# A change to a kernel

A Trainium2 kernel in raw Bass. Each change is traced through the code before it is run; then its result is given, and at the end why.

## The inputs

From the reference program:

~~~python
kernel_name = 'mk_conv_attn_hybrid_d4_conv_nhwc256_r2_5c16b1'
~~~

The reference program's inputs, by name, type and shape:

~~~text
x: float32 [1, 32, 32, 128]
L0_conv_qkv_w: float32 [384, 128]
L0_conv_qkv_b: float32 [384]
L0_conv_proj_w: float32 [128, 128]
L0_conv_proj_b: float32 [128]
L0_conv_rpb: float32 [8, 13, 13]
L1_conv_wq_proj: float32 [128, 128]
L1_conv_bq_proj: float32 [128]
L1_conv_wk_proj: float32 [128, 128]
L1_conv_bk_proj: float32 [128]
L1_conv_wv_proj: float32 [128, 128]
L1_conv_bv_proj: float32 [128]
L1_conv_wq_a: float32 [128, 128]
L1_conv_bq_a: float32 [128]
L1_conv_wk_a: float32 [128, 128]
L1_conv_bk_a: float32 [128]
L1_conv_wv_a: float32 [128, 128]
L1_conv_bv_a: float32 [128]
L1_conv_wo_a: float32 [128, 128]
L1_conv_bo_a: float32 [128]
L1_conv_conv_w: float32 [5, 5, 128, 128]
L1_conv_conv_b: float32 [128]
L1_conv_ln1_g: float32 [128]
L1_conv_ln1_b: float32 [128]
L1_conv_ln2_g: float32 [128]
L1_conv_ln2_b: float32 [128]
L2_attn_Wqkv: float32 [128, 384]
L2_attn_Wproj: float32 [128, 128]
L2_attn_bproj: float32 [128]
L2_ffn_Wr: float32 [128, 8]
L2_ffn_br: float32 [8]
L2_ffn_ln_g: float32 [8, 128]
L2_ffn_ln_b: float32 [8, 128]
L2_ffn_W1: float32 [8, 128, 512]
L2_ffn_b1: float32 [8, 512]
L2_ffn_W2: float32 [8, 512, 128]
L2_ffn_b2: float32 [8, 128]
L3_attn_W_q: float32 [128, 64]
L3_attn_W_k: float32 [128, 64]
L3_attn_W_v: float32 [128, 64]
L3_attn_W_o: float32 [64, 128]
L3_attn_b_o: float32 [128]
L3_ffn_gate_w: float32 [128, 8]
L3_ffn_gate_b: float32 [8]
L3_ffn_w1: float32 [8, 128, 512]
L3_ffn_b1: float32 [8, 512]
L3_ffn_w2: float32 [8, 512, 128]
L3_ffn_b2: float32 [8, 128]
~~~

## The kernel

This version passes the check below. Parts that the changes do not touch are left out, as marked.

~~~python
from contextlib import ExitStack
import concourse.bass as bass
from concourse import mybir
P = 128
IMG = 32
T = IMG * IMG // P
N = T * P
HALF = 512
F32 = mybir.dt.float32
F32R = mybir.dt.float32r
U32 = mybir.dt.uint32
U8 = mybir.dt.uint8
# ... lines 13 to 52 left out
COMBINE = [(i, k) for part in range(2) for i in range(2) for k in range(SC // 2 * part, SC // 2 * (part + 1))]
def by_act(m, every):
    return (m % every == every - 1) if every > 0 else (m % -every != -every - 1)
def act_copies(n, every):
    return n // every if every > 0 else n - n // -every
VEC = {}
for _name, _cols in (("n0_q_b", 4), ("n0_k_b", 4), ("n1_q_b", 4), ("n1_k_b", 4), ("L0_conv_proj_b", 1),
                     ("L1_conv_bq_proj", 1), ("L1_conv_bk_proj", 1), ("L1_conv_bv_proj", 1),
                     ("L1_conv_conv_b", 1), ("L2_ffn_ln_g", E), ("L2_ffn_ln_b", E), ("L2_ffn_b1", E * FC),
                     ("L3_ffn_b1", E * FC), ("L3_ffn_b2", E)):
    VEC[_name] = (sum(c for _, c in VEC.values()), _cols)
NVEC = sum(c for _, c in VEC.values())
ROWVEC = ["L0_conv_v_b", "L1_conv_bv_a", "L1_conv_bo_a", "L1_conv_ln1_g", "L1_conv_ln1_b", "L1_conv_ln2_g",
          "L1_conv_ln2_b", "L2_attn_bproj", "L3_attn_b_o"]
NROW = len(ROWVEC) * P + 2 * E
PASSES = ((0, 0), (0, 1), (1, 0))
NORMS = ["ln1", "ln2", "na", "nb", "nn", "nc", "nd"]
def norm_groups(name):
    return ((0, 4), (4, 7), (7, 8)) if name in ("ln1", "ln2", "na") else ((0, 4), (4, 8))
def norm_group(name, t):
    return [t < t1 for _, t1 in norm_groups(name)].index(True)
KINDS = {
    "turned_ps": [("x1t_ps", 2), ("n1t_ps", 2), ("gt_ps", 2), ("nb_tps", 2),
                  ("nd_tps", 2)],
    "product_ps": [("kv_ps", 2), ("conv_ps", 2)],
    "values_ps": [("n0_v_ps", 3), ("l1_v_ps", 2)],
    "act_copied": [("fold_turned", 2), ("fold_made", 1), ("kv_high", 2), ("kvpad_ready", 2), ("gT_ready", 2),
                   ("nb_T", 2), ("nd_T", 2)],
# ... lines 81 to 87 stand in the diff
    "values_turned_ps": [("n0_vt", T), ("n1_vt", T)],
    "values_copied": [("n0_vc", T), ("n1_vc", T)],
    "queries_split": [("n0_qm", T), ("n1_qm", T), ("n2_qm", T)],
    "scores_ps": [("n0_s", HEADS), ("n1_s", HEADS), ("n2_s", T), ("n3_s", T)],
    "scores_read": [("n0_sr", HEADS)],
    "row_maxima": [("n1_nmx", HEADS), ("n2_nmx", T), ("n3_nmx", T)],
    "probabilities": [("n0_p", HEADS), ("n1_p", HEADS), ("n2_p", T * NH4), ("n3_p", 2 * T)],
    "turned_p_ps": [("n0_pt", HEADS), ("n2_pt", T)],
    "turned_p_act": [("n0_pta", act_copies(HEADS, N0_ACT)), ("n2_pta", T)],
    "turned_p_dve": [("n0_ptd", HEADS - act_copies(HEADS, N0_ACT))],
    "with_values_ps": [("n0_pv", HEADS // 4), ("n1_pv", HEADS // 4), ("n2_pv", T), ("n3_pv", 2 * T)],
    "output": [("n0_o", T), ("n1_o", T), ("n2_o", T)],
    "turned_output_ps": [("n0_ot", T), ("n1_ot", T), ("n2_ot", T)],
    "turned_output": [("n0_oT", T), ("n1_oT", T), ("n2_oT", T), ("n3_oT", 4)],
    "projected_ps": [("n0_proj", T), ("n1_proj", T), ("n2_proj", T), ("n3_proj", T)],
    "residual_added": [("n0_add", T), ("n1_add", T), ("n2_add", T), ("n3_add", T)],
}
for _kind, _count in (("lg_ps", 2), ("lg", 1), ("ex", 1)):
    KINDS["expert_" + _kind] = [(f"m2_{_kind}", 2), (f"m3_{_kind}", _count)]
for _kind, _first, _second in (("fc1", NT, 2 * E), ("fc2", NT, E), ("h", FC * NT, FC * E), ("y", NT, E)):
    KINDS["expert_" + _kind] = [("m2_" + _kind, _first), ("m3_" + _kind, _second)]
KINDS["constants"] = [("rpb_zero", 1), ("gavg_ready", 1), ("shift_ready", 1), ("ident_ready", 2), ("rmask_ready", 1),
                      ("islow_ready", 1)]
KINDS["late_constants"] = [("w3_sums", 1), ("tables_ready", 1)]
KINDS["gathered"] = [("m3_gathered", T), ("slotrow_ps", 1)]
KINDS["hot_made"] = [("m3_hot_ready", T), ("m3_xg_dve", 1)]
KINDS["slots_made"] = [("m3_before", 2), ("m3_slot", 1)]
KINDS["n3_prepared"] = [("places_ready", 3), ("w3_twice", 1), ("n3_ones", 1), ("n3_k_high", 2)]
# ... lines 116 to 120 left out
for _group in (("ln1", "nb", "nc", "nd"), ("ln2", "nn")):
# ... lines 122 to 137 left out
def build(nc, A, out):
    with ExitStack() as ctx:
# ... lines 140 to 145 left out
        def S(name):
            name = PLACE.get(name, (name, 0))[0]
            if name not in sems:
                sems[name] = ctx.enter_context(nc.semaphore(name))
            return sems[name]
        def at(name, k):
            return S(name), PLACE.get(name, (name, 0))[1] + k
# ... lines 153 to 203 left out
        bK = tabs[:, 2 * N:3 * N].rearrange("p (t c) -> p t c", t=T)
# ... lines 205 to 208 left out
        nT = sb("nT", [P, N])
# ... lines 210 to 217 left out
        aK = sb("aK", [P, T, P])
# ... lines 219 to 247 left out
        shift_by = sb("shift_by", [P, 2, 4])
        st = sb("st", [P, 3, T, 6])
        mv = sb("mv", [P, 3, T, 2])
# ... lines 251 to 255 left out
        rstd = sb("rstd", [P, 3, T])
# ... lines 257 to 268 left out
        before = sb("before", [P, T, E])
# ... lines 270 to 282 left out
        xpart = qr
# ... lines 284 to 386 left out
        def _(sp):
# ... lines 388 to 429 left out
            for i in range(2):
                sp.wait_ge(*at(f"y_ready_{i}", 1))
                sp.dma_start(out_v[:, 4 * i:4 * i + 4, :], aK[:, 4 * i:4 * i + 4, :]).then_inc(S("y_out"), 16)
            sp.wait_ge(*at("y_out", 2 * 16))
        @block.gpsimd
        def _(pool):
# ... lines 436 to 466 left out
            def token_root(name, i):
                k = NORMS.index(name) % 3
                t0, t1 = norm_groups(name)[i]
                root(name, i, ve[:, k, t0:t1], rstd[:, k, t0:t1], t1 - t0)
            def token_roots(name):
                token_root(name, 0)
                token_root(name, 1)
# ... lines 474 to 523 left out
            def split_stacks(name):
                for t in range(T):
                    if t == 0:
                        pool.wait_ge(*at(f"{name}_st", 16))
                    if name == "n1" and t == T - 1:
                        token_root("ln1", 0)
# ... lines 530 to 539 left out
                    if name == "n1":
                        if t == 0:
                            pool.wait_ge(*at("kvpad_ready", 2))
                            pool.tensor_tensor(kv_low, kvpad.rearrange("p r w -> p (r w)"), kv_high[:, :].bitcast(F32),
                                               ALU.subtract).then_inc(S("kv_low"), 1)
# ... lines 545 to 556 left out
            def add_bias(i):
                v = aK[:, 4 * i:4 * i + 4, :]
# ... lines 559 to 595 left out
            pool.tensor_tensor(convw_low[:, :, :], convw[:, :, :], convw_high[:, :, :].bitcast(F32),
                               ALU.subtract).then_inc(S("conv_w_low"), 1)
            pool.wait_ge(*at("n0_sr", HEADS))
            pool.memset(kvpad[:, :, :], 0.0).then_inc(S("kvpad_zero"), 1)
            pool.wait_ge(*at("kvpad_zero", 1))
# ... lines 601 to 604 left out
            token_root("ln2", 0)
# ... lines 606 to 608 left out
            token_root("na", 0)
            add_bias(0)
            token_root("ln1", 1)
# ... lines 612 to 614 left out
            token_root("ln2", 1)
            token_root("ln1", 2)
            split_heads(3)
            token_root("ln2", 2)
            token_root("na", 1)
            token_root("na", 2)
# ... lines 621 to 631 left out
            def shifted_root(name, i):
                token_root(name, 0)
                k = NORMS.index(name) % 3
                link(pool.tensor_tensor(shift_by[:, i, :], mv[:, k, 0:4, 0], rstd[:, k, 0:4], ALU.mult))
                pool.tensor_scalar(shift_by[:, i, :], shift_by[:, i, :], -1.0, None, ALU.mult).then_inc(S("m2_shift"), 1)
# ... lines 637 to 659 left out
                        pool.indirect_dma_start(out=y_back[:, r, t, :], out_offset=None, in_=y_dram[h],
                                                in_offset=bass.IndirectOffsetOnAxis(ap=back_of[:, r, t:t + 1], axis=0),
                                                bounds_check=TH * P - 1, oob_is_err=False).then_inc(S(f"y_back_{t // 2}"), 16)
            for j in range(NT):
                rows_in(j)
                if j == 2:
                    token_root("nb", 1)
                if j == 5:
                    token_root("nn", 1)
            rows_back(0)
            count(places, [[1, SLOTS]], 0).then_inc(S("places_ready"), 1)
            count(placecol, [[P, SC]], 1).then_inc(S("places_ready"), 1)
            count(placeoff, [[CAP, E]], 0).then_inc(S("places_ready"), 1)
            pool.wait_ge(*at("places_ready", 3))
            pool.wait_ge(*at("late_in", 16))
            copy(w3qk[:, :, :, :], w3q[:, 0:2, :].unsqueeze(2).broadcast_to([P, 2, 2, U])).then_inc(S("w3_twice"), 1)
            pool.wait_ge(*at("w3_twice", 1))
            link(pool.memset(q_low[U:P, :].bitcast(F32), 0.0))
            link(pool.memset(k_high[U:P, :].bitcast(F32), 0.0))
            pool.memset(k_high[U:U + 1, :].bitcast(F32), 1.0).then_inc(S("n3_ones"), 1)
            pool.wait_ge(*at("n3_ones", 1))
            rows_back(1)
            token_roots("nc")
            for t in range(0, T, 4):
                v = aK[:, t:t + 4, :]
                pool.wait_ge(*at("nc_norm", t + 4))
                link(pool.tensor_tensor(v, v, row("L3_attn_b_o").unsqueeze(1).broadcast_to([P, 4, P]), ALU.add))
                pool.tensor_tensor(v, v, bK[:, t:t + 4, :], ALU.add).then_inc(S("xb3_ready"), 1)
            for i in range(2):
# ... lines 689 to 699 stand in the diff
            pool.tensor_tensor(aK[:, 0:4, :], aK[:, 0:4, :], cK[:, 0:4, :], ALU.add).then_inc(S("y_ready_0"), 1)
        @block.scalar
        def _(act):
            def evac2(dst, banks, ready, done, bias=None):
                for i in range(2):
                    act.wait_ge(*at(ready, i + 1))
                    if bias is None:
                        ins = act.activation(halves(dst)[i], ps[:, banks[i], :], ACT.Copy)
                    else:
                        ins = act.activation(halves(dst)[i], ps[:, banks[i], :], ACT.Identity, bias=bias)
                    ins.then_inc(S(done), 1)
            def turned_half(dst, bank, ready, done, i, rows=P):
                act.wait_ge(*at(ready, i + 1))
                act.activation(halves(dst)[i][0:rows], ps[0:rows, bank + i, :], ACT.Copy).then_inc(S(done), 1)
            def stack_highs(name, layer):
                for u in range(16):
                    act.wait_ge(*at(f"{name}_st_ps", u + 1))
                    if u >= 4:
                        act.wait_ge(*at(f"{name}_st", u - 3))
                    k, a = u // 4, 1 - u % 2
                    low = a + layer * a
                    act.activation(pT[:, u % 4, :].bitcast(F32R), ps[:, u % 4, :], ACT.Identity,
                                   bias=lowbias[:, layer, a, k:k + 1], scale=islow[:, low:low + 1]).then_inc(S(f"{name}_xh"), 1)
            act.wait_ge(*at("islow_ready", 1))
            act.wait_ge(*at("low_bias", 2))
            stack_highs("n0", 0)
            def evac_pT(name, m, w):
                act.wait_ge(*at(f"{name}_pt", m + 1))
                if m >= 8:
                    act.wait_ge(*at(f"{name}_pv", (m - 8) // 4 + 1))
                act.activation(pT[:, m % 8, 0:w], ps[:, 4 + m % 2, 0:w], ACT.Copy).then_inc(S(f"{name}_pta"), 1)
            def o_copy(name, t, bank, rows=P):
                act.wait_ge(*at(f"{name}_ot", t + 1))
                act.activation(oT[0:rows, P * t:P * t + P], ps[0:rows, bank, 0:P], ACT.Copy).then_inc(S(f"{name}_oT"), 1)
            def output_steps(name, s):
                t, r = divmod(s - O_COPY, NH8)
                if r == 0 and 0 <= t < T:
                    act.wait_ge(*at(f"{name}_pv", 2 * t + 2))
                    act.activation(vsb[:, :, :], ps[:, 6 + t % 2, 0:2 * P].rearrange("p (a n) -> p a n", a=2),
                                   ACT.Copy).then_inc(S(f"{name}_vc"), 1)
# ... lines 740 to 743 left out
            act.activation(w_turned, ps[:, 3, 0:3 * P].rearrange("p (a c) -> p a c", a=3), ACT.Copy).then_inc(S("fold_turned"), 1)
            act.activation(b_turned[:, :, :], ps[:, 3, 3 * P:3 * P + 8].rearrange("p (a k) -> p a k", a=2),
                           ACT.Copy).then_inc(S("fold_turned"), 1)
            act.wait_ge(*at("fold_ps", 2))
            act.activation(w_fold, ps[:, 3, :].rearrange("p (a c) -> p a c", a=4), ACT.Copy).then_inc(S("fold_made"), 1)
            act.wait_ge(*at("conv_in", 16))
            act.activation(convw_high[:, :, :], convw[:, :, :], ACT.Copy).then_inc(S("conv_w_high"), 1)
            for s in range(HEADS + N0_V + 17):
                n = s - N0_EXP
                if 0 <= n < HEADS:
# ... lines 754 to 756 left out
                    act.activation(v, v, ACT.Exp, bias=nmx[:, t, h:h + 1], scale=-1.0).then_inc(S("n0_p"), 1)
# ... lines 758 to 763 left out
            act.wait_ge(*at("kvpad_zero", 1))
            for dst, done in ((kv_high[:, :].rearrange("p (r w) -> p r w", w=IMG + 4), "kv_high"), (kvpad, "kvpad_ready")):
                for i in range(2):
                    act.wait_ge(*at("kv_ps", i + 1))
                    act.activation(dst[:, 2 + 16 * i:18 + 16 * i, 2:2 + IMG], ps[:, 6 + i, :].rearrange("p (r w) -> p r w", w=IMG),
                                   ACT.Identity, bias=b_kv[:, :]).then_inc(S(done), 1)
            def conv_out(i):
                act.wait_ge(*at("conv_ps", i + 1))
                act.activation(halves(eT)[i], ps[:, 3, :], ACT.Identity, bias=col("L1_conv_conv_b")).then_inc(S("gT_ready"), 1)
            def maxima_rows(f):
                act.wait_ge(*at("n1_mr", f + 1))
                dst = q1[f // 2 % Q_COPIES][Q3:Q3 + 4, 4 * (f % 2):4 * (f % 2) + 4, :].rearrange("p (g a) n -> p g a n", a=2)
                for a in range(2):
                    act.activation(dst[:, :, a, :], ps[Q3:Q3 + 4, 2, 0:P].unsqueeze(1).broadcast_to([4, 2, P]), ACT.Copy,
                                   scale=parity[Q3:Q3 + 4, a:a + 1]).then_inc(S("n1_row"), 1)
            def n2_turned(i, bank):
                act.wait_ge(*at("na_tps", i + 1))
                act.activation(halves(nT)[i], ps[:, bank, :], ACT.Copy).then_inc(S("na_T"), 1)
            def n2_keys(i):
                act.wait_ge(*at("n2_k_ps", i + 1))
                act.activation(halves(bT)[i], ps[:, (4, 3)[i], :], ACT.Copy).then_inc(S("n2_k"), 1)
            def n2_values(i):
# ... lines 786 to 788 left out
                act.activation(vaug4[:, 4 * i:4 * i + 4, :, 0:HD4], ps[:, (5, 0)[i], :].rearrange("p (t h d) -> p t h d", t=4, h=NH4),
                               ACT.Copy).then_inc(S("n2_v"), 1)
# ... lines 791 to 809 left out
            def n2_exp(t):
# ... lines 811 to 813 left out
                for h in range(NH4):
                    act.activation(pS[:, t % 4, P * h:P * h + P], ps[:, t % 2, P * h:P * h + P], ACT.Exp,
                                   bias=nmx[:, t, h:h + 1]).then_inc(S("n2_p"), 1)
            def n2_turned_p(t):
# ... lines 818 to 820 left out
                act.activation(pT[:, t % 4, :], ps[:, 2 + t % 2, :], ACT.Copy).then_inc(S("n2_pta"), 1)
# ... lines 822 to 824 left out
            def m2_turned(i):
                act.wait_ge(*at("nb_tps", i + 1))
                act.activation(halves(oT)[i], ps[:, 7 - i, :], ACT.Copy).then_inc(S("nb_T"), 1)
            def n2_output(t):
                act.wait_ge(*at("n2_ot", t + 1))
                act.activation(oT[:, P * t:P * t + P], n2_tail(t)[:, 0:P], ACT.Copy).then_inc(S("n2_oT"), 1)
# ... lines 831 to 844 left out
            act.activation(halves(aT)[1], ps[:, 2, :], ACT.Copy, scale=HD4 ** -0.5).then_inc(S("n2_q"), 1)
            n2_keys(1)
            n2_values(1)
            def normalise_first(name, src, dst, i):
                k = NORMS.index(name) % 3
                act.wait_ge(*at("m2_shift", i + 1))
                for t in range(4):
                    act.activation(dst[:, t, :], src[:, t, :], ACT.Identity, bias=shift_by[:, i, t:t + 1],
                                   scale=rstd[:, k, t:t + 1]).then_inc(S(f"{name}_norm"), 1)
            normalise_first("nb", aK, bK, 0)
# ... lines 855 to 858 left out
            normalise_first("nn", bK, cK, 1)
# ... lines 860 to 869 left out
            for j in range(NT):
                h, i = divmod(j, TH)
                if j == M2_B2:
                    for k in range(2):
                        act.wait_ge(*at("m2_cwt_ps", k + 1))
                        act.activation(cwT[:, HALF * k:HALF * k + HALF], ps[0:E, 6 + k, :], ACT.Copy).then_inc(S("m2_cwT"), 1)
# ... lines 876 to 882 left out
                if j >= 2:
                    act.wait_ge(*at("m2_fc2", j - 1))
                for c in range(FC):
                    act.activation(hid[:, j % 2, c, :], ps[:, 2 + j % 2, P * c:P * c + P], ACT.Gelu,
                                   bias=tile_b1[:, h, i, c:c + 1]).then_inc(S("m2_h"), 1)
            for i in range(2):
                turned_half(nT, 0, "nc_tps", "nc_T", i)
            for i in range(2):
                act.wait_ge(*at("n3_q_ps", i + 1))
                act.activation(halves(q_high)[i], ps[:, 2 + i, :], ACT.Copy, scale=U ** -0.5).then_inc(S("n3_q_high"), 1)
                act.wait_ge(*at("n3_k_ps", i + 1))
                act.activation(halves(k_masked)[i], ps[:, 4 + i, :], ACT.Copy, scale=neglo[:, 0:1]).then_inc(S("n3_k_masked"), 1)
            def maxima_row(i):
                act.wait_ge(*at("n3_row_ps", i + 1))
                act.activation(halves(q_low)[i][U:U + 1], ps[0:1, 7, :], ACT.Copy).then_inc(S("n3_row"), 1)
            def turned_sums(u):
                act.wait_ge(*at("n3_pv", T * (u // 2 + 1)))
                act.activation(oT[0:U + 1, 2 * P * u:2 * P * u + 2 * P], ps[0:U + 1, 6 + u // 2, 2 * P * (u % 2):2 * P * (u % 2) + 2 * P],
                               ACT.Copy).then_inc(S("n3_oT"), 1)
            maxima_row(0)
            for g in range(2 * T):
                act.wait_ge(*at("n3_st", g + 1))
                if g >= T:
                    act.wait_ge(*at("n3_pv", g - T + 1))
                act.activation(pT[:, g % T, :], ps[:, 4 + g % 2, :], ACT.Exp).then_inc(S("n3_p"), 1)
                if g == 5:
                    maxima_row(1)
                if g == 10:
                    turned_sums(0)
# ... lines 912 to 919 stand in the diff
                w = min(HALF, SLOTS - HALF * c)
                act.activation(xg[:, HALF * c:HALF * c + w], ps[:, c, 0:w], ACT.Copy).then_inc(S("m3_xg_act"), 1)
                if c == 0:
                    act.wait_ge(*at("slotrow_ps", 1))
                    act.activation(slotrow[:, :].rearrange("p (a n) -> p a n", a=2), ps[:, 6:8, :],
                                   ACT.Copy).then_inc(S("slotrow"), 1)
            def turned_high(g):
                act.wait_ge(*at("m3_turned_ps", g + 1))
                k0, k1 = TURNS[g]
                act.activation(ypart[:, 0, k0:k1, :], ps[:, 1 + g % 2, 0:P * (k1 - k0)].rearrange("p (k c) -> p k c", c=P),
                               ACT.Copy).then_inc(S("m3_high"), 1)
            for e in range(E):
                for c in range(FC):
                    act.wait_ge(*at("m3_fc1", 2 * e + c // 2 + 1))
                    if e >= 2 and c == 0:
                        act.wait_ge(*at("m3_fc2", e - 1))
                    act.activation(hid3(e)[:, c, :], ps[:, 3 + 2 * (e % 2) + c // 2, CAP * (c % 2):CAP * (c % 2) + CAP],
                                   ACT.Relu, bias=col("L3_ffn_b1", FC * e + c)).then_inc(S("m3_h"), 1)
                if e == E - 2:
                    turned_high(0)
                    turned_high(1)
            turned_high(2)
            turned_high(3)
            for i in range(2):
                act.wait_ge(*at("m3_combined", 15 + 5 * i))
                act.activation(halves(cT)[i], ps[:, 3 + i, :], ACT.Copy).then_inc(S("m3_outT"), 1)
        @block.tensor
        def _(pe):
            def mm(dst, lhsT, rhs, start=True, stop=True):
                return pe.matmul(dst, lhsT, rhs, start=start, stop=stop, skip_group_check=True)
            def warm(n, bank):
                for _ in range(n):
                    mm(ps[:, bank, 0:2 * P], w0[:, 0, :], first[:, 0:2 * P])
            def turn4(bank, srcs, cols=P, rows=P):
                for j, src in enumerate(srcs):
                    ins = pe.transpose(ps[0:rows, bank, cols * j:cols * j + cols], src, ident[0:cols, 0:cols])
                return ins
# ... lines 957 to 964 left out
            def tokens_to_channels(ready, banks, src, norm):
                for i in range(2):
                    pe.wait_ge(*at(norm, 4 * i + 4))
                    turn4(banks[i], [src[:, 4 * i + j, :] for j in range(4)]).then_inc(S(ready), 1)
# ... lines 969 to 989 left out
            def stack_products(name, k_src, k_w, q_src, q_w):
                for u in range(16):
# ... lines 992 to 1001 left out
                    if name == "n1" and u == 13:
                        pe.wait_ge(*at("kv_fold", 2))
                        product("kv_ps", (6, 7), w_kv, nT)
# ... lines 1005 to 1010 left out
            stack_products("n0", nT, w0[:, 1, :], nT, w0[:, 0, :])
            bias_columns(1)
            pe.wait_ge(*at("n0_st", 16))
            for k, (k0, n) in enumerate(N0_TILES):
                ins = mm(ps[0:n, k // 4, P * (k % 4):P * (k % 4) + P], nT[:, k0:k0 + n], w0[:, 2, :])
# ... lines 1016 to 1019 left out
            turn4(3, [w1[:, a, :] for a in range(3)])
# ... lines 1021 to 1032 left out
            warm(7, 3)
# ... lines 1034 to 1086 left out
            for bank in (4, 5):
                turn4(bank, [ident[:, :]] * 3)
            first_attention()
            warm(2, 3)
            group_average(1, 2)
            warm(3, 3)
# ... lines 1093 to 1095 left out
            stack_products("n1", nT, w_fold[:, 1, :], nT, w_fold[:, 0, :])
            pe.wait_ge(*at("n1_st", 16))
            values("l1_v_ps", (1, 2), nT, w_fold[:, 2, :], P)
            pe.wait_ge(*at("topi_ready", 1))
            for i in range(2):
                turn4(4 + i, [halves(xT)[i][:, P * j:P * j + P] for j in range(4)]).then_inc(S("x1t_ps"), 1)
            pe.wait_ge(*at("kvpad_ready", 2))
            for i in range(2):
                turn4(6 + i, [halves(nT)[i][:, P * j:P * j + P] for j in range(4)]).then_inc(S("n1t_ps"), 1)
# ... lines 1105 to 1117 left out
            def conv_step(s):
                for i, (s0, s1) in enumerate(CONV_STEPS):
# ... lines 1120 to 1122 left out
                    if s == CONV_TURN[i]:
                        pe.wait_ge(*at("gT_ready", i + 1))
                        turn4(3, [halves(eT)[i][:, P * j:P * j + P] for j in range(4)]).then_inc(S("gt_ps"), 1)
# ... lines 1126 to 1172 left out
            def n2_turn(i, bank):
# ... lines 1174 to 1178 left out
                turn4(bank, [bK[:, 4 * i + j, :] for j in range(4)]).then_inc(S("na_tps"), 1)
# ... lines 1180 to 1182 left out
            def n2_queries_keys(i):
# ... lines 1184 to 1186 left out
                mm(ps[:, 2, :], w2a[:, 0:P], halves(nT)[i]).then_inc(S("n2_q_ps"), 1)
                mm(ps[:, (4, 3)[i], :], w2a[:, P:2 * P], halves(nT)[i]).then_inc(S("n2_k_ps"), 1)
            def n2_values(i):
                for j in range(4):
                    ins = mm(ps[:, (5, 0)[i], P * j:P * j + P], halves(nT)[i][:, P * j:P * j + P], w2a[:, 2 * P:3 * P])
# ... lines 1192 to 1203 left out
            def n2_turn_p(t):
# ... lines 1205 to 1209 left out
                turn4(2 + t % 2, [pS[:, t % 4, P * h:P * h + P] for h in range(NH4)]).then_inc(S("n2_pt"), 1)
# ... lines 1211 to 1250 left out
            def channels_half(norm, i):
                pe.wait_ge(*at(f"{norm}_norm", 4 * i + 4))
                turn4(i, [bK[:, 4 * i + j, :] for j in range(4)]).then_inc(S(f"{norm}_tps"), 1)
            def values_half(name, i, wv, n):
                for j in range(4):
                    ins = mm(ps[:, 6 + i, n * j:n * j + n], halves(nT)[i][:, P * j:P * j + P], wv)
                ins.then_inc(S(f"{name}_v_ps"), 1)
            def router(pre, k, bank, src, ready, tiles):
                for t in tiles:
                    if t % 4 == 0:
                        pe.wait_ge(*at(ready, t // 4 + 1))
                    ins = mm(ps[:, bank, E * t:E * t + E], src[:, P * t:P * t + P], rout[:, k, :])
                    if t % 4 == 3:
                        ins.then_inc(S(f"{pre}_lg_ps"), 1)
# ... lines 1265 to 1280 left out
            def m2_turn(i):
                pe.wait_ge(*at("nb_norm", 4 * i + 4))
                turn4(7 - i, [bK[:, 4 * i + j, :] for j in range(4)]).then_inc(S("nb_tps"), 1)
# ... lines 1284 to 1313 left out
            router("m2", 0, 7, oT, "nb_T", range(0, 4))
# ... lines 1315 to 1340 left out
            for s in range(NT + M2_FC2):
# ... lines 1342 to 1369 left out
                if s == 3:
                    router("m2", 0, 7, oT, "nb_T", range(4, T))
# ... lines 1372 to 1388 left out
            warm(7, 3)
            pe.wait_ge(*at("m2_acc", T))
            channels_half("nc", 0)
            warm(4, 3)
            channels_half("nc", 1)
            pe.wait_ge(*at("w3_twice", 1))
            for i in range(2):
                pe.wait_ge(*at("nc_T", i + 1))
                for a, name in enumerate(("n3_q_ps", "n3_k_ps")):
                    mm(ps[:, 2 + 2 * a + i, :], w3qk[:, a, :, :].rearrange("p r u -> p (r u)"), halves(nT)[i]).then_inc(S(name), 1)
# ... lines 1399 to 1426 left out
            def n3_project(t):
                pe.wait_ge(*at("n3_oT", t // 2 + 1))
                if t < 4:
                    pe.wait_ge(*at("n3_nmx", T))
                else:
                    pe.wait_ge(*at("n3_add", t - 3))
                mm(ps[:, t % 4, 0:P + 1], oT[0:U + 1, P * t:P * t + P], w3o[:, :]).then_inc(S("n3_proj"), 1)
            pe.wait_ge(*at("n3_ones", 1))
            pe.wait_ge(*at("n3_q_high", 2))
            pe.wait_ge(*at("n3_q", 2))
            pe.wait_ge(*at("n3_k", 2))
            for t in range(5):
                n3_scores(t)
            n3_maxima_row(0)
            n3_scores(5)
            pe.wait_ge(*at("n3_v", 2))
            pe.wait_ge(*at("n3_k_high", 2))
            pe.wait_ge(*at("w3_sums", 1))
            for g in range(2 * T + 2):
                if g < 2 * T:
                    n3_turned_scores(g)
                if g in (1, 3):
                    n3_scores(6 + g // 2)
                if g >= 2:
                    n3_with_values(g - 2)
                if g == 5:
                    n3_maxima_row(1)
                if g == 13:
                    for t in range(4):
# ... lines 1456 to 1472 stand in the diff
                for a in range(2):
                    for c, k0, k1 in cuts:
                        ins = mm(ps[:, c, 0:k1 - k0], xpart[:, a, t, :], hot(t)[:, k0:k1],
                                 start=t == 0 and a == 0, stop=t == T - 1 and a == 1)
                ins.then_inc(S("m3_gathered"), 1)
            pe.wait_ge(*at("slot_diagonal", 1))
            pe.wait_ge(*at("places_ready", 3))
            for i in range(2):
                ins = mm(ps[:, 6 + i, :], onesr[:, :], slotd[:, 4 * i:4 * i + 4, :])
            ins.then_inc(S("slotrow_ps"), 1)
            def m3_fc2(e):
                pe.wait_ge(*at("m3_h", FC * (e + 1)))
                if e >= 2:
                    pe.wait_ge(*at("m3_y", e - 1))
                for c in range(FC):
                    ins = mm(ps[:, 0 if e % 2 else 7, 0:CAP], fw2[:, e, c, :], hid3(e)[:, c, :], start=c == 0, stop=c == FC - 1)
                ins.then_inc(S("m3_fc2"), 1)
            def m3_turn(g):
                k0, k1 = TURNS[g]
                pe.wait_ge(*at("m3_clean", g // 2 + 1))
                if g >= 2:
                    pe.wait_ge(*at("m3_low", g - 1))
                turn4(1 + g % 2, [yT[:, P * k:P * k + P] for k in range(k0, k1)]).then_inc(S("m3_turned_ps"), 1)
            def m3_out_turn(i):
                pe.wait_ge(*at("m3_outT", i + 1))
                turn4(5 + i, [halves(cT)[i][:, P * j:P * j + P] for j in range(4)]).then_inc(S("m3_out_ps"), 1)
            def m3_combine(part):
                for j in range(SC):
                    n = SC * part + j
# ... lines 1502 to 1540 left out
        def _(dve):
            link = Chain(dve, S("dve_chain"))
            def group_norm(i, bank, norm):
# ... lines 1544 to 1546 left out
                link(dve.bn_aggr(mv[:, 0, 0, :], st[:, 0, 0:2, :]))
                link(dve.tensor_copy(ge[:, 0:1], mv[:, 0, 0, 0:1]))
                dve.scalar_tensor_tensor(ge[:, 1:2], mv[:, 0, 0, 0:1], mv[:, 0, 0, 0:1], mv[:, 0, 0, 1:2],
# ... lines 1550 to 1553 left out
                link(dve.scalar_tensor_tensor(gv[:, :], gm[:, 0:1], gm[:, 0:1], gm[:, 1:2], ALU.mult, ALU.subtract))
                dve.tensor_scalar(gv[:, :], gv[:, :], -1.0, 1e-5, ALU.mult, ALU.add).then_inc(S("g_var"), 1)
                dve.wait_ge(*at("g_root", i + 1))
                for k in range(2):
                    dve.tensor_scalar(halves(nT)[k], halves(xT)[k], gm[:, 0:1], grs[:, :],
                                      ALU.subtract, ALU.mult).then_inc(S(norm), 1)
            def stats_of(name, src, t):
                dve.bn_stats(st[:, NORMS.index(name) % 3, t, :], src[:, t, :]).then_inc(S(f"{name}_norm_st"), 1)
            def mean_of(name, t):
                k = NORMS.index(name) % 3
                dve.wait_ge(*at(f"{name}_norm_st", t + 1))
                dve.bn_aggr(mv[:, k, t, :], st[:, k, t, :]).then_inc(S(f"{name}_norm_mv"), 1)
                t0, t1 = norm_groups(name)[norm_group(name, t)]
                if t == t1 - 1:
                    dve.wait_ge(*at(f"{name}_norm_mv", t + 1))
                    dve.tensor_scalar(ve[:, k, t0:t1], mv[:, k, t0:t1, 1], 1e-5, None,
                                      ALU.add).then_inc(S(f"{name}_var"), 1)
            def normalise_tile(name, src, dst, t):
                k = NORMS.index(name) % 3
                dve.wait_ge(*at(f"{name}_root", norm_group(name, t) + 1))
                dve.tensor_scalar(dst[:, t, :], src[:, t, :], mv[:, k, t, 0:1], rstd[:, k, t:t + 1],
                                  ALU.subtract, ALU.mult).then_inc(S(f"{name}_norm"), 1)
# ... lines 1576 to 1585 left out
            def normalise_half(name, src, dst, i):
                for t in range(4 * i, 4 * i + 4):
                    normalise_tile(name, src, dst, t)
# ... lines 1589 to 1608 left out
            def stack_lows(name):
                for v in range(16):
                    if name == "n1" and v == 5:
                        dve.wait_ge(*at("loc_ps", 1))
                        for a, bias in enumerate(("L1_conv_bq_proj", "L1_conv_bk_proj")):
                            dve.tensor_scalar(loc[:, a, :], ps[:, 5, T * a:T * a + T], 1.0 / P, col(bias),
# ... lines 1615 to 1620 left out
                    bias = b_fold[:, 1 - v % 2, g:g + 1] if name == "n1" else col("n0_q_b" if v % 2 else "n0_k_b", g)
                    dve.scalar_tensor_tensor(dst[:, g, HALF * i:HALF * i + HALF], ps[:, v % 4, :], bias, pT[:, v % 4, :],
                                             ALU.add, ALU.subtract).then_inc(S(f"{name}_st"), 1)
            dve.wait_ge(*at("first_in", 16))
            stack_lows("n0")
            def evac_values(ready, done, banks, dst, bias=None, halves_of=(0, 1)):
                for i in halves_of:
# ... lines 1628 to 1631 left out
                    if bias is None:
                        ins = dve.tensor_copy(d, src)
                    else:
                        ins = dve.tensor_tensor(d, src, bias.rearrange("p (h d) -> p h d", d=HD8).unsqueeze(1)
# ... lines 1636 to 1686 left out
            dve.tensor_reduce(n_mean[:, :], nT[:, :].rearrange("p (t n) -> p t n", t=T), AX.X, ALU.add).then_inc(S("loc_sum"), 1)
            dve.wait_ge(*at("bias_fold", 1))
            stack_lows("n1")
            def residual(ready, done, banks, dst, bias, halves_of=(0, 1)):
                for i in halves_of:
                    dve.wait_ge(*at(ready, i + 1))
                    dve.tensor_tensor(dst[:, 4 * i:4 * i + 4, :], ps[:, banks[i], :].rearrange("p (t c) -> p t c", t=4),
                                      row(bias).unsqueeze(1).broadcast_to([P, 4, P]), ALU.add).then_inc(S(done), 1)
# ... lines 1695 to 1700 left out
            def gain_tile(name, src, gain, t):
                dve.wait_ge(*at(f"{name}_norm_mv", t + 1))
                dve.scalar_tensor_tensor(src[:, t, :], src[:, t, :], mv[:, NORMS.index(name) % 3, t, 0:1], row(gain),
                                         ALU.subtract, ALU.mult).then_inc(S(f"{name}_norm_gain"), 1)
            def add_tile(name, src, plus, t):
                dve.wait_ge(*at(f"{name}_root", norm_group(name, t) + 1))
                dve.wait_ge(*at(f"{name}_norm_gain", t + 1))
                dve.scalar_tensor_tensor(plus[:, t, :], src[:, t, :], rstd[:, NORMS.index(name) % 3, t:t + 1], plus[:, t, :],
                                         ALU.mult, ALU.add).then_inc(S(f"{name}_norm"), 1)
            def early_norms(s):
                def tile(first):
                    return s - first if first <= s < first + 4 else None
                if (t := tile(51)) is not None:
                    gain_tile("ln1", bK, "L1_conv_ln1_g", t)
                if (t := tile(53)) is not None:
                    dve.wait_ge(*at("g_tok", 1))
                    add_tile("ln1", bK, cK, t)
# ... lines 1718 to 1724 left out
                if (t := tile(60)) is not None:
                    add_tile("ln2", cK, aK, t)
                if (t := tile(61)) is not None:
                    dve.wait_ge(*at("ln2_norm", t + 1))
                    stats_of("na", aK, t)
                if (t := tile(62)) is not None:
                    mean_of("na", t)
                if (t := tile(67)) is not None:
                    normalise_tile("na", aK, bK, t)
                if s in (73, 74, 75):
                    gain_tile("ln1", bK, "L1_conv_ln1_g", s - 69)
# ... lines 1736 to 1740 left out
            for s in range(HEADS + N1_V + 9):
# ... lines 1742 to 1745 left out
                if r == 0 and 0 <= t < T:
                    dve.wait_ge(*at("n1_proj", t + 1))
                    dve.tensor_tensor(bK[:, t, :], ps[:, 6 + t % 2, 0:P], bK[:, t, :], ALU.add).then_inc(S("n1_add"), 1)
                if r == 1 and 0 <= t < T:
                    dve.wait_ge(*at("n1_add", t + 1))
                    stats_of("ln1", bK, t)
# ... lines 1752 to 1767 left out
                if s == N2_PRODUCTS + 3:
                    dve.wait_ge(*at("g_tok", 2))
                    for t in range(4, 7):
                        add_tile("ln1", bK, cK, t)
# ... lines 1772 to 1775 left out
                if s in (1, 2):
                    residual("x1t_ps", "x1_tok", (4, 5), aK, "L1_conv_ln2_b", (s - 1,))
                if s in (3, 4):
                    residual("n1t_ps", "n1_tok", (6, 7), bK, "L1_conv_bo_a", (s - 3,))
# ... lines 1780 to 1786 left out
            def n2_residual(t):
                dve.wait_ge(*at("n2_proj", t + 1))
                dve.wait_ge(*at(f"xb2_ready_{t // 4}", 1))
                dve.tensor_tensor(aK[:, t, :], n2_tail(t)[:, P:2 * P], aK[:, t, :], ALU.add).then_inc(S("n2_add"), 1)
            def nb_stats(t):
                dve.wait_ge(*at("n2_add", t + 1))
                stats_of("nb", aK, t)
# ... lines 1794 to 1797 left out
            gain_tile("ln1", bK, "L1_conv_ln1_g", 7)
            for t in range(4, 7):
                add_tile("ln2", cK, aK, t)
            add_tile("ln1", bK, cK, 7)
# ... lines 1802 to 1805 left out
            stats_after("na", aK, "ln2", 4, 7)
# ... lines 1807 to 1810 left out
            add_tile("ln2", cK, aK, 7)
            stats_after("na", aK, "ln2", 7, 8)
            mean_of("na", 7)
            n2_normalise(1)
            for t in range(4, 7):
                normalise_tile("na", aK, bK, t)
            n2_residual(0)
            n2_normalise(2)
            normalise_tile("na", aK, bK, 7)
# ... lines 1820 to 1830 left out
            half_stats("nn", bK, 0, "nb")
# ... lines 1832 to 1834 left out
            def router_logits(pre, k, bank, t0, t1, ready, done):
                n = t1 - t0
                v = lg[:, t0:t1, :]
                dve.wait_ge(*at(f"{pre}_lg_ps", ready))
                link(dve.tensor_tensor(v, ps[:, bank, E * t0:E * t1].rearrange("p (t e) -> p t e", e=E),
                                       rrow[:, k, :].unsqueeze(1).broadcast_to([P, n, E]), ALU.add))
                link(dve.tensor_reduce(lm[:, t0:t1], v, AX.X, ALU.max))
                dve.tensor_tensor(v, v, over_experts(lm[:, t0:t1], n), ALU.subtract).then_inc(S(f"{pre}_lg"), 1)
                dve.wait_ge(*at(f"{pre}_lg", done))
# ... lines 1844 to 1919 left out
            def second_biases(i):
                dve.wait_ge(*at("m2_b2_ps", i + 1))
                v = aK[:, 4 * i:4 * i + 4, :]
                dve.tensor_tensor(v, ps[:, 6 + i, :].rearrange("p (t c) -> p t c", t=4), v, ALU.add).then_inc(S("m2_b2"), 1)
            def combine(k):
                dve.wait_ge(*at("m2_b2", 2))
                dve.wait_ge(*at(f"y_back_{k}", 16 * 2 * TOPK))
                for t in (2 * k, 2 * k + 1):
                    link(dve.scalar_tensor_tensor(aK[:, t, :], y_back[:, 0, t, :], weight[:, 0, t:t + 1], aK[:, t, :],
                                                  ALU.mult, ALU.add))
                    dve.scalar_tensor_tensor(aK[:, t, :], y_back[:, 1, t, :], weight[:, 1, t:t + 1], aK[:, t, :],
                                             ALU.mult, ALU.add).then_inc(S("m2_acc"), 1)
                for t in (2 * k, 2 * k + 1):
                    dve.wait_ge(*at("m2_acc", t + 1))
                    stats_of("nc", aK, t)
                for t in (2 * k, 2 * k + 1):
                    mean_of("nc", t)
            router_logits("m2", 0, 7, 0, 4, 1, 1)
# ... lines 1938 to 1961 left out
            for s in range(NT + M2_FC2):
# ... lines 1963 to 1974 left out
                if s == 0:
                    normalise_half("nb", aK, bK, 1)
                if s == 1:
                    half_stats("nn", bK, 1, "nb")
                if s == 3:
                    router_logits("m2", 0, 7, 4, T, 2, 2)
# ... lines 1981 to 1984 left out
                if s == 6:
                    normalise_half("nn", bK, cK, 1)
# ... lines 1987 to 2000 left out
                if s in (23, 24):
                    second_biases(s - 23)
                if s in (27, 30):
                    combine((s - 27) // 3)
            combine(2)
            combine(3)
            normalise_half("nc", aK, bK, 0)
            normalise_half("nc", aK, bK, 1)
            for i in range(2):
                dve.wait_ge(*at("n3_q_high", i + 1))
                dve.scalar_tensor_tensor(halves(q_low)[i][0:U], ps[0:U, 2 + i, :], U ** -0.5,
                                         halves(q_high)[i][0:U].bitcast(F32), ALU.mult, ALU.subtract).then_inc(S("n3_q"), 1)
                dve.wait_ge(*at("n3_k_masked", i + 1))
                dve.tensor_tensor(halves(k_stack)[i], ps[:, 4 + i, :], halves(k_masked)[i].bitcast(F32),
                                  ALU.add).then_inc(S("n3_k"), 1)
            for t in range(T):
                dve.wait_ge(*at("n3_s", t + 1))
                dve.tensor_reduce(nmx[:, t, 0:1], ps[:, 2 * (t % 2):2 * (t % 2) + 2, :], AX.XY, ALU.max,
                                  negate=True).then_inc(S("n3_nmx"), 1)
                if t == 1:
                    evac_values("n3_v_ps", "n3_v", (6, 7), lambda i: vaug1[:, 4 * i:4 * i + 4, 0:U].unsqueeze(2))
            dve.wait_ge(*at("xb3_ready", 2))
            for t in range(T):
                dve.wait_ge(*at("n3_proj", t + 1))
                link(dve.reciprocal(rs[:, t % 2, 0:1], ps[:, t % 4, P:P + 1]))
                dve.scalar_tensor_tensor(aK[:, t, :], ps[:, t % 4, 0:P], rs[:, t % 2, 0:1], aK[:, t, :],
                                         ALU.mult, ALU.add).then_inc(S("n3_add"), 1)
                dve.wait_ge(*at("n3_add", t + 1))
# ... lines 2029 to 2037 stand in the diff
            dve.scalar_tensor_tensor(rank[:, :, :], cw[:, :, :], 1.0, kept[:, :, :], ALU.is_lt, ALU.mult).then_inc(S("m3_hot"), 1)
            dve.wait_ge(*at("m3_hot", 1))
            link(dve.tensor_tensor(before[:, 1:T, :], rank[:, 1:T, :], rank[:, 0:T - 1, :], ALU.add))
            link(dve.tensor_copy(before[:, 0, :], rank[:, 0, :]))
            link(dve.tensor_tensor(before2[:, 2:T, :], before[:, 2:T, :], before[:, 0:T - 2, :], ALU.add))
            link(dve.tensor_copy(before2[:, 0:2, :], before[:, 0:2, :]))
            dve.tensor_tensor(before[:, 4:T, :], before2[:, 4:T, :], before2[:, 0:4, :], ALU.add).then_inc(S("m3_before"), 1)
            dve.tensor_copy(before[:, 0:4, :], before2[:, 0:4, :]).then_inc(S("m3_before"), 1)
            dve.wait_ge(*at("m3_ex", 1))
            link(dve.tensor_reduce(sm[:, :], ex[:, :, :], AX.X, ALU.add))
            link(dve.reciprocal(rsm[:, :], sm[:, :]))
            link(dve.tensor_tensor(lmask[:, :], rsm[:, :], rsm[:, :], ALU.not_equal))
            link(dve.copy_predicated(rsm[:, :], lmask[:, :], fills[:, 0, 0:T]))
            dve.wait_ge(*at("m3_pos", 1))
            dve.wait_ge(*at("places_ready", 3))
            pos = ps[:, 3, 0:T * E].rearrange("p (t e) -> p t e", e=E)
            link(dve.scalar_tensor_tensor(cw[:, :, :], pos, float(CAP) + 0.5, rank[:, :, :], ALU.is_lt, ALU.mult))
            link(dve.tensor_tensor(ex[:, :, :], pos, placeoff.unsqueeze(1).broadcast_to([P, T, E]), ALU.add))
            link(dve.tensor_tensor(ex[:, :, :], ex[:, :, :], cw[:, :, :], ALU.mult))
            link(dve.tensor_reduce(slot[:, :], ex[:, :, :], AX.X, ALU.add))
            dve.tensor_scalar(slot[:, :], slot[:, :], -1.0, None, ALU.add).then_inc(S("m3_slot"), 1)
            dve.wait_ge(*at("m3_slot", 1))
            for t in range(T):
                if t >= 2:
                    dve.wait_ge(*at("m3_gathered", t - 1))
                dve.tensor_scalar(hot(t), places, slot[:, t:t + 1], None, ALU.is_equal).then_inc(S("m3_hot_ready"), 1)
            dve.wait_ge(*at("m3_gathered", T))
            dve.tensor_copy(xg[:, HALF:2 * HALF], ps[:, 1, :]).then_inc(S("m3_xg_dve"), 1)
# ... lines 2066 to 2072 left out
            def turned_low(g):
                dve.wait_ge(*at("m3_high", g + 1))
                k0, k1 = TURNS[g]
                dve.tensor_tensor(ypart[:, 1, k0:k1, :], ps[:, 1 + g % 2, 0:P * (k1 - k0)].rearrange("p (k c) -> p k c", c=P),
                                  ypart[:, 0, k0:k1, :].bitcast(F32), ALU.subtract).then_inc(S("m3_low"), 1)
# ... lines 2078 to 2101 left out
            for i in range(2):
                dve.wait_ge(*at("m3_out_ps", i + 1))
                y, m, f, r = (v[:, 4 * i:4 * i + 4, :] for v in (cK, nanm, bK, aK))
# ... lines 2105 to 2154 left out
~~~

## The check

Each version is built for the chip and then run in the instruction-level simulator with its race detector on. The run must end, and the outputs must be finite and agree with the reference within bounds. A version can fail by a data race, a semaphore race, a deadlock, NaN or inf, wrong values, a read of memory that it has not written, or a refusal by the build. The simulator fills memory that was never written with NaN and refuses most reads of bytes that still belong to an earlier tile.

## Change 1, to the kernel above

~~~diff
--- before.py
+++ after.py
@@ -81,7 +81,7 @@
     "dve_made": [("n0_v", 3), ("loc_sum", 1), ("loc_ready", 2),
                  ("topi_ready", 1), ("l1_v", 2), ("x1_tok", 2), ("n1_tok", 2), ("g_tok", 2)],
     "normalised": [("g0_norm", 2), ("g1_norm", 2)],
-    "pool_made": [("kvpad_zero", 1), ("xb2_ready_0", 1), ("m2_shift", 2), ("xb2_ready_1", 1), ("xb3_ready", 2)],
+    "pool_made": [("kvpad_zero", 1), ("xb2_ready_0", 1), ("m2_shift", 2), ("xb2_ready_1", 1), ("xb3_ready", 2), ("m3_shift", 1)],
     "stack_ps": [("n0_st_ps", 16), ("n1_st_ps", 16)],
     "stack_rounded": [("n0_xh", 16), ("n1_xh", 16)],
     "stacked": [("n0_st", 16), ("n1_st", 16)],
@@ -689,11 +689,17 @@
                 pool.wait_ge(*at("n3_k", i + 1))
                 copy(halves(k_high)[i][0:U], halves(k_stack)[i][0:U].bitcast(F32)).then_inc(S("n3_k_high"), 1)
                 pool.wait_ge(*at("n3_k_high", i + 1))
-            token_roots("nd")
-            pool.wait_ge(*at("nd_norm", T))
-            pool.wait_ge(*at("x_high", 1))
-            pool.tensor_tensor(xpart[:, 1, :, :], bK[:, :, :], xpart[:, 0, :, :].bitcast(F32), ALU.subtract).then_inc(S("x_low"), 1)
+            token_root("nd", 0)
+            link(pool.tensor_tensor(shift_by[:, 0, :], mv[:, 0, 0:4, 0], rstd[:, 0, 0:4], ALU.mult))
+            pool.tensor_scalar(shift_by[:, 0, :], shift_by[:, 0, :], -1.0, None, ALU.mult).then_inc(S("m3_shift"), 1)
+            token_root("nd", 1)
+            for i in range(2):
+                pool.wait_ge(*at("nd_norm", 4 * i + 4))
+                pool.wait_ge(*at("x_high", i + 1))
+                pool.tensor_tensor(xpart[:, 1, 4 * i:4 * i + 4, :], bK[:, 4 * i:4 * i + 4, :],
+                                   xpart[:, 0, 4 * i:4 * i + 4, :].bitcast(F32), ALU.subtract).then_inc(S("x_low"), 1)
             pool.wait_ge(*at("m3_slot", 1))
+            pool.wait_ge(*at("m3_hot_ready", 4))
             pool.tensor_tensor(slotd, ident[:, :].unsqueeze(1).broadcast_to([P, T, P]),
                                slot[:, :].unsqueeze(2).broadcast_to([P, T, P]), ALU.mult).then_inc(S("slot_diagonal"), 1)
             pool.wait_ge(*at("y_clean", 1))
@@ -912,8 +918,14 @@
                     turned_sums(1)
             turned_sums(2)
             turned_sums(3)
-            evac2(nT, (0, 1), "nd_tps", "nd_T")
-            act.activation(xpart[:, 0, :, :], bK[:, :, :], ACT.Copy).then_inc(S("x_high"), 1)
+            act.wait_ge(*at("m3_shift", 1))
+            for t in range(4):
+                act.activation(bK[:, t, :], aK[:, t, :], ACT.Identity, bias=shift_by[:, 0, t:t + 1],
+                               scale=rstd[:, 0, t:t + 1]).then_inc(S("nd_norm"), 1)
+            for i in range(2):
+                turned_half(nT, 4, "nd_tps", "nd_T", i)
+                act.wait_ge(*at("nd_norm", 4 * i + 4))
+                act.activation(xpart[:, 0, 4 * i:4 * i + 4, :], bK[:, 4 * i:4 * i + 4, :], ACT.Copy).then_inc(S("x_high"), 1)
             router_exp("m3", 0, T, 1)
             act.wait_ge(*at("m3_gathered", T))
             for c in (0, 2):
@@ -1456,17 +1468,19 @@
                         n3_project(t)
             for t in range(4, T):
                 n3_project(t)
-            warm(4, 5)
-            tokens_to_channels("nd_tps", (0, 1), bK, "nd_norm")
-            router("m3", 1, 2, nT, "nd_T", range(T))
+            for i in range(2):
+                warm((2, 4)[i], 6)
+                pe.wait_ge(*at("nd_norm", 4 * i + 4))
+                turn4(4 + i, [bK[:, 4 * i + j, :] for j in range(4)]).then_inc(S("nd_tps"), 1)
+                router("m3", 1, 7, nT, "nd_T", range(4 * i, 4 * i + 4))
             warm(6, 5)
             pe.wait_ge(*at("m3_hot", 1))
             mm(ps[:, 3, 0:T * E], upper[:, :], rank[:, :, :], stop=False)
             pe.wait_ge(*at("m3_before", 2))
             mm(ps[:, 3, E:T * E], ones[:, :], before[:, 0:T - 1, :], start=False).then_inc(S("m3_pos"), 1)
             warm(8, 5)
-            pe.wait_ge(*at("x_high", 1))
-            pe.wait_ge(*at("x_low", 1))
+            pe.wait_ge(*at("x_high", 2))
+            pe.wait_ge(*at("x_low", 2))
             cuts = [(c, HALF * c, min(HALF * c + HALF, SLOTS)) for c in range(3)]
             for t in range(T):
                 pe.wait_ge(*at("m3_hot_ready", t + 1))
@@ -2029,9 +2043,8 @@
                 stats_of("nd", aK, t)
                 mean_of("nd", t)
             dve.wait_ge(*at("n3_add", T))
-            for i in range(2):
-                normalise_half("nd", aK, bK, i)
-            router_logits("m3", 1, 2, 0, T, 2, 1)
+            normalise_half("nd", aK, bK, 1)
+            router_logits("m3", 1, 7, 0, T, 2, 1)
             link(dve.tensor_scalar(kept[:, :, :], lg[:, :, :], 0.0, None, ALU.is_ge))
             link(dve.tensor_tensor(cm2, kept[:, :, :].unsqueeze(2).broadcast_to([P, T, E, E]), tril, ALU.mult))
             link(dve.tensor_reduce(cw[:, :, :], cm2, AX.X, ALU.add))
~~~

### Trace

1. The hunks, in order.
 - KINDS: `pool_made` gains `("m3_shift", 1)` at its end.
 - Pool: `token_roots("nd")` becomes root 0, two operations on `shift_by[:, 0, :]`, `m3_shift`, then root 1. `x_low` becomes two halves. A wait on `m3_hot_ready` 4 is added before `slotd`.
 - Scalar: four activations write `bK[:, 0:4, :]` and increment `nd_norm`. The two `nd_T` copies read banks 4 and 5. `x_high` becomes two halves.
 - Tensor: the turns go to banks 4 and 5, the warm products to bank 6, the router to bank 7. The waits on `x_high` and `x_low` become 2.
 - Vector: only `normalise_half("nd", aK, bK, 1)` stays, and the logits read bank 7.

2. `m3_shift` in `pool_made`. The counts in list order are 1, 1, 2, 1, 2, 1, so if places are cumulative, `at("m3_shift", 1)` waits for 8. Pool increments `xb3_ready` twice before the nd section, so the eighth increment is the shift. All names of the kind are incremented by Pool in that order. This closes.

3. Operands of the shift. `NORMS.index("nd")` is 6 and 6 % 3 = 0, so `mv[:, 0, 0:4, 0]` and `rstd[:, 0, 0:4]` are nd's own slots. `mean_of` waits `nd_norm_mv` before `ve` is written, and root 0 reads that `ve`. The body of `root` is left out, but the same sequence (root, link, tensor_scalar) stands in `shifted_root`. The earlier readers of `shift_by[:, 0, :]` are the nb activations. Scalar runs them long before `n3_k_masked`; Vector's `n3_k` waits for that, and Pool waits for `n3_k`. The overwrite is ordered.

4. Does Scalar read finished `aK` tiles 0 to 3? Vector increments `n3_add` for tile t, waits `n3_add` t+1, then takes its statistics. Group 0 of nd is (0, 4), so `nd_var` 1 follows `n3_add` 4. Root 0 and `m3_shift` 1 come after it. The Scalar reads are ordered.

5. PSUM reuse. Bank 6 is warmed after `n3_project(7)`, which waits `n3_oT` 7 // 2 + 1 = 4, so all four `turned_sums` reads of banks 6 and 7 are over. Banks 4 and 5 were read by the Exp of g = 0..15, which come before `turned_sums(3)` on Scalar, whose FIFO and `n3_oT` 4 cover them. The router in bank 7 waits `nd_T` 1 for t = 0 and `nd_T` 2 for t = 4. It increments `m3_lg_ps` at t = 3 and t = 7, two in all, and Vector waits for 2. `warm(6, 5)` follows the wait on `nd_T` 2, after which Scalar's read of bank 5 is done. Tensor write against Scalar read in one bank, which the Trainium skill's PSUM page names as a collision, does not arise here.

6. Who increments `nd_norm`, and is the order fixed? Scalar: `act.activation(bK[:, t, :], aK[:, t, :], ...).then_inc(S("nd_norm"), 1)` for t = 0, 1, 2, 3. Vector: `normalise_tile` for t = 4, 5, 6, 7, each ending in `.then_inc(S(f"{name}_norm"), 1)`. Both write one semaphore. The waits read it as a prefix: PE waits `at("nd_norm", 4)` and then transposes `bK` tiles 0..3, Pool waits 4 before reading `bK[:, 0:4]`, and Scalar waits 4 itself.

7. Question: must the four Scalar increments precede Vector's first? Vector's waits before tile 4 are `n3_add` T, which is its own, and `nd_root` 2. `nd_root` 2 comes from Pool's root 1. Pool's order is root 0, shift, `m3_shift`, root 1; root 1 works on the `ve` that `nd_var` 2 announces, from Vector. No printed Pool wait between `m3_shift` and root 1 is on Scalar's normalised tiles. `n3_add` 8 leads back through `n3_proj` 8 to `n3_oT` 4, which Scalar finishes before its `m3_shift` wait, so it orders only `turned_sums`. The printed path thus holds no edge from Scalar's `nd_norm` increments to Vector's.

8. A permitted schedule with base B for the nd section: Scalar has passed `m3_shift` and finished tiles 0 and 1, count B+2. Vector, released by root 2, finishes tiles 4 and 5, count B+4. PE's `wait_ge(nd_norm, 4)` passes, and `turn4(4, ...)` reads `bK[:, 2, :]` and `bK[:, 3, :]`, which Scalar may not have written. Even Scalar 0 and Vector 4 is allowed. So a wait can be met by different increments, and a data race on `bK` follows from it.

9. Does the passing code show the same shape closed some other way? For nb, Scalar's `normalise_first("nb", aK, bK, 0)` and Vector's `normalise_half("nb", aK, bK, 1)` also share a semaphore. But Vector first runs `router_logits("m2", 0, 7, 0, 4, 1, 1)`, which waits `m2_lg_ps` 1. That comes from the PE router after `nb_T` 1, after `nb_tps` 1, after PE's wait on `nb_norm` 4. There the wait is met before Vector adds anything. In the nd section the logits come after `normalise_half`, so that chain is missing.

10. Timing: root 0 is ready after tile 3 of `n3_add`, while root 2 needs tiles 4 to 7, so Scalar probably finishes first in simulated time. That makes the values likely right, but the order is accidental. A detector that follows semaphore edges sees two unordered incrementers of a waited semaphore.

11. `x_high` and `x_low`. Scalar increments `x_high` after each half and Pool waits i + 1; both are single-engine counters. PE waits 2 and 2. No printed KINDS entry holds these names; lines 116 to 120 are left out, so a placement there cannot be confirmed. `xpart` aliases `qr`, some of whose earlier readers are in lines not printed.

12. The `m3_hot_ready` 4 wait on Pool. Vector's `hot(3)` needs `m3_gathered` 2, which needs PE past `x_low` 2. Pool increments `x_low` twice before this wait. PE waits `slot_diagonal` only after all eight gathers. There is no cycle.

13. Weighing. Bank reuse, shift operands, counts and deadlock close. What stays open is `nd_norm`, incremented by Scalar and Vector with no ordering edge while PE, Pool and Scalar wait for its first four counts. This is met before any numerical comparison. The related race on `bK` tiles comes from the same cause, but the semaphore is the primary fault. The forecast is a failure as a semaphore race.

Verdict before the run: it fails with a semaphore race (chance of passing: 10 in 100).

### Result

The version failed with a semaphore race.

~~~text
SemaphoreRace: DVE (I-9245) increments semaphore 169:ln1_norm_and_later from 28 to 29 and is not ordered after PE (I-6832)'s wait for it >= 28, which can be met by Activation (I-2700) (incremented it to 25), Activation (I-2701) (incremented it to 26), Activation (I-2702) (incremented it to 27), Activation (I-2703) (incremented it to 28) and also by Activation (I-2700) (incremented it to 25), Activation (I-2701) (incremented it to 26), Activation (I-2702) (incremented it to 27) and this update: on hardware the wait may pass after either.
~~~

## Trying a fix

Steps 6 to 8 found this. The message's 28 is the first 24 counts plus `nd_norm` 4: Scalar's four increments reach 28, and Vector's tile 4 takes 28 to 29. Vector needs a wait on `nd_norm` 4 before tile 4, which restores the order missing in step 7.

~~~diff
--- before.py
+++ after.py
@@ -2044,4 +2044,5 @@
                 mean_of("nd", t)
             dve.wait_ge(*at("n3_add", T))
+            dve.wait_ge(*at("nd_norm", 4))
             normalise_half("nd", aK, bK, 1)
             router_logits("m3", 1, 7, 0, T, 2, 1)
~~~

Vector's four increments now follow Scalar's four, the ones that every wait for 28 counts, so no wait for `nd_norm` 4 can be met by another set. Scalar needs only `m3_shift`, which follows statistics that Vector has already made, so no cycle appears. No count or tile changes. The remaining risk is a second fault behind this one, in the placement of `x_high` and `x_low` or in the aliases of `qr`, whose lines are left out. Chance of passing: 83 in 100.

The patched version passed the check.

The pass confirms that the added wait ends the semaphore race and lets no second fault show in the check; the patched version was not run on a chip. The patch cures the fault, because Vector's first `nd_norm` increment now follows Scalar's four. It gives up the overlap of Vector's tiles 4 to 7 with Scalar's tiles 0 to 3. A separate semaphore for Scalar's four increments, with the waits changed to match, could keep that overlap (not run).

## Why change 1 failed

The deciding rule, which the message bears out: where every increment adds 1, as here, a wait for at least a count is safe from a further increment only if that increment is ordered after the wait, or after the increments that the wait counted. Before the change Vector alone incremented `nd_norm`, in tile order, so its own program order gave this.

The Trainium skill's architecture page says that engines run in parallel and synchronise only through semaphores, so a chip can transpose a stale tile. The usual timing probably hides it (not run).

The trace in hindsight. The forecast was right. Step 7 decided it by finding no edge from Scalar's `nd_norm` increments to Vector's, and step 8 gave schedules of the message's kind. Step 9 correctly named the chain through `router_logits("m2", 0, 7, 0, 4, 1, 1)` that orders the nb case. The patched version passes with only the new wait added, so the `m3_shift` placement, the left-out body of `root`, and the `x_high`, `x_low` and `xpart` lines bring no failure in the check; steps 2, 3 and 11 rested in part on lines that are left out.

To carry over. When a change moves part of a normalisation loop to another engine but keeps one counting semaphore, check, for each wait that reads the count as a prefix, that every increment it does not count is ordered after that wait or after the increments that it counts.
